# A change to a kernel

A Trainium2 kernel in raw Bass. Each change is traced through the code before it is run; then its result is given, and at the end why.

## The inputs

From the reference program:

~~~python
kernel_name = 'mk_decoder_postln_d2_seqx_r8_857a95'
~~~

The reference program's inputs, by name, type and shape:

~~~text
x: float32 [32, 128, 128]
ctx_1024: float32 [32, 77, 128]
L0_attn_Wp: float32 [128, 256]
L0_attn_bp: float32 [256]
L0_attn_g1: float32 [4, 256]
L0_attn_Whg: float32 [4, 256, 768]
L0_attn_bhg: float32 [4, 768]
L0_attn_Wo: float32 [4, 384, 256]
L0_attn_bo: float32 [4, 256]
L0_attn_g2: float32 [4, 256]
L0_attn_gf: float32 [256]
L0_attn_Wf: float32 [256, 128]
L0_attn_bf: float32 [128]
L0_xattn_Wq: float32 [128, 128]
L0_xattn_bq: float32 [128]
L0_xattn_Wk: float32 [128, 128]
L0_xattn_bk: float32 [128]
L0_xattn_Wv: float32 [128, 128]
L0_xattn_bv: float32 [128]
L0_xattn_Wo: float32 [128, 128]
L0_xattn_bo: float32 [128]
L0_xattn_w1: float32 [64, 3]
L0_xattn_b1: float32 [64]
L0_xattn_w2: float32 [64, 64]
L0_xattn_b2: float32 [64]
L0_xattn_w3: float32 [1, 64]
L0_xattn_b3: float32 [1]
L0_ffn_signatures_raw: float32 [64, 128]
L0_ffn_knot_values: float32 [8]
L0_ffn_temperature: float32 [1]
L0_ffn_compress_w1: float32 [128, 32]
L0_ffn_compress_b1: float32 [32]
L0_ffn_compress_w2: float32 [32, 2]
L0_ffn_compress_b2: float32 [2]
L0_ffn_spline_w1: float32 [64, 2, 16]
L0_ffn_spline_b1: float32 [64, 16]
L0_ffn_spline_w2: float32 [64, 16, 1]
L0_ffn_spline_b2: float32 [64, 1]
L0_ffn_directions: float32 [64, 128]
L0_ffn_norm_gamma: float32 [128]
L0_ffn_norm_beta: float32 [128]
L0_ffn_output_scale: float32 [1]
L1_attn_adaptive_scale: float32 [16]
L1_attn_Wq: float32 [1024, 128]
L1_attn_bq: float32 [1024]
L1_attn_Wk: float32 [1024, 128]
L1_attn_bk: float32 [1024]
L1_attn_Wv: float32 [1024, 128]
L1_attn_bv: float32 [1024]
L1_attn_Wo: float32 [128, 1024]
L1_attn_bo: float32 [128]
L1_attn_gamma: float32 [128]
L1_attn_beta: float32 [128]
L1_xattn_W_Q: float32 [128, 128]
L1_xattn_b_Q: float32 [128]
L1_xattn_W_K: float32 [128, 128]
L1_xattn_b_K: float32 [128]
L1_xattn_W_V: float32 [128, 128]
L1_xattn_b_V: float32 [128]
L1_xattn_W_O: float32 [128, 128]
L1_xattn_b_O: float32 [128]
L1_ffn_w_gate: float32 [128, 8]
L1_ffn_w_expert: float32 [128, 128]
L1_ffn_b_expert: float32 [128]
~~~

## The kernel

This version passes the check below. Parts that the changes do not touch are left out, as marked.

~~~python
from contextlib import ExitStack
import numpy as np
import concourse.bass as bass
from concourse import mybir
F32 = mybir.dt.float32
I32 = mybir.dt.int32
U32 = mybir.dt.uint32
ALU = mybir.AluOpType
ACT = mybir.ActivationFunctionType
AX = mybir.AxisListType
P = 128
B = 32
T = 128
# ... lines 14 to 16 left out
GROUP = GB * T
NG = NT // GROUP
# ... lines 19 to 25 left out
        self.sem = ctx.enter_context(nc.semaphore(name))
        self.per, self.weight, self.credits = per, weight, credits
    def after(self, i, k=1):
# ... lines 29 to 36 left out
    def sb(self, name, shape, dt=F32):
        return self.ctx.enter_context(self.nc.sbuf_tensor(f"{self.tag}_{name}", shape, dt))
    def ps(self, name, shape, dt=F32):
        return self.ctx.enter_context(self.nc.psum_tensor(f"{self.tag}_{name}", shape, dt))
    def count(self, name, per=1, weight=1, credits=0):
        c = Count(self.ctx, self.nc, f"{self.tag}_{name}", per, weight, credits)
        self.numbers.append(c.sem.num)
        return c
# ... lines 45 to 60 left out
        "mean": t.sb("mean", [P, P]),
        "centre": t.sb("centre", [P, P]),
        "eps": t.sb("eps", [P, 1]),
# ... lines 64 to 73 left out
            pool.memset(c["centre"][:, :], -1.0 / D).then_inc(cleared.sem, 1)
# ... lines 75 to 90 left out
KH = HID // P
# ... lines 92 to 94 left out
def min_gru(nc, const, xT, x, Wp, bp, g1, Whg, bhg, Wo, bo, g2, gf, Wf, bf):
    with ExitStack() as ctx:
        t = Tools(ctx, nc, "gru")
        U = 2
        QN = 2 * NL
# ... lines 100 to 116 left out
        sq = [t.sb(f"sq{u}", [P, KH, GROUP]) for u in range(U)]
# ... lines 118 to 121 left out
        inv = [t.sb(f"inv{u}", [P, GROUP]) for u in range(U)]
# ... lines 123 to 128 left out
        gain = t.sb("gain", [P, KH, GROUP])
# ... lines 130 to 150 left out
        inv_ready = lanes("inv_ready", QN)
# ... lines 152 to 176 left out
        ORDER = []
        waiting = [("pre_stat", 0, 0, 0, 0)]
        for l in range(NL):
            for u in range(U):
# ... lines 181 to 192 left out
                own = [[(kind, of, u, 0, 0) for kind in part] for part in extras]
# ... lines 194 to 212 left out
        def at(i, where):
# ... lines 214 to 228 left out
        with nc.Block() as block:
# ... lines 230 to 252 left out
            def _(pe):
                mm = nc.tensor.matmul
                pe.wait_ge(loaded[NL].sem, loaded[NL].after(0, 7))
                mm(ps_out[0][:, 0:1], const["centre"][:, :], bf_c[:, :], start=True, stop=True).then_inc(bias_mm.sem, 1)
# ... lines 257 to 327 left out
                        mm(ps_stat[u][:, :], const["mean"][:, :], sq[u][:, 0, :], start=True, stop=True).then_inc(end_stat[u].sem, 1)
                run(pe, step)
            @block.scalar
            def _(act):
# ... lines 332 to 339 left out
                def inverse(u, i, k, stat, ln, done, bias, scale, shift):
                    act.wait_ge(stat[u].sem, stat[u].after(i, k))
                    f(lnr[u][:, :], ps_stat[u][:, :], ACT.Ln, bias=bias, scale=scale).then_inc(ln[u].sem, 1)
                    act.wait_ge(ln[u].sem, ln[u].after(i, k))
                    f(inv[u][:, :], lnr[u][:, :], ACT.Exp, bias=shift, scale=-0.5).then_inc(done[u].sem, 1)
# ... lines 345 to 420 left out
            def _(dve):
# ... lines 422 to 454 left out
                def step(kind, i, u, l, c):
# ... lines 456 to 484 left out
                    elif kind == "gain":
                        q = 2 * l + 1
                        dve.wait_ge(inv_ready[u].sem, inv_ready[u].after(i, q + 1))
                        for m in range(KH):
                            v.tensor_scalar(gain[:, m, :], inv[u][:, :], INV_NORM_MAX, g2_c[:, l, m:m + 1], ALU.min, ALU.mult).then_inc(gain_ready[u].sem, 1)
                        dve.wait_ge(gain_ready[u].sem, gain_ready[u].after(i, (l + 1) * KH))
                        v.scalar_tensor_tensor(hidden(u, i), gain[:, :, :], 1.0, hidden(u, i), ALU.add, ALU.mult).then_inc(h_ready[u].sem, KH)
# ... lines 492 to 495 left out
                    elif kind == "end_out":
                        dve.wait_ge(end_inv[u].sem, end_inv[u].after(i, 2))
                        v.tensor_tensor(group_of(xT, i, u, U), total[u][:, :], inv[u][:, :], ALU.mult).then_inc(xT_ready[u].sem, 1)
# ... lines 499 to 501 left out
class Norm:
    def __init__(self, t, const, name, per, y, sq, logs, inv, bank, y_credits=0):
        self.const, self.y, self.sq, self.logs, self.inv, self.bank = const, y, sq, logs, inv, bank
        self.y_ready = t.count(f"{name}_y_ready", per, credits=y_credits)
        self.mean_ready = t.count(f"{name}_mean_ready", per)
        self.centred = t.count(f"{name}_centred", per)
# ... lines 508 to 510 left out
        self.inv_ready = t.count(f"{name}_inv_ready", per)
    def mean(self, nc, pe, i, n):
        pe.wait_ge(self.y_ready.sem, self.y_ready.after(i, n + 1))
        nc.tensor.matmul(self.bank[:, :], self.const["mean"][:, :], self.y[:, :], start=True, stop=True).then_inc(self.mean_ready.sem, 1)
    def variance(self, nc, pe, i, n):
        pe.wait_ge(self.sq_ready.sem, self.sq_ready.after(i, n + 1))
        nc.tensor.matmul(self.bank[:, :], self.const["mean"][:, :], self.sq[:, :], start=True, stop=True).then_inc(self.var_ready.sem, 1)
# ... lines 518 to 520 left out
    def square(self, nc, act, i, n):
        act.wait_ge(self.centred.sem, self.centred.after(i, n + 1))
        nc.scalar.activation(self.sq[:, :], self.y[:, :], ACT.Square).then_inc(self.sq_ready.sem, 1)
    def inverse(self, nc, act, i, n):
        act.wait_ge(self.var_ready.sem, self.var_ready.after(i, n + 1))
        nc.scalar.activation(self.logs[:, :], self.bank[:, :], ACT.Ln, bias=self.const["eps"][:, :]).then_inc(self.log_ready.sem, 1)
        act.wait_ge(self.log_ready.sem, self.log_ready.after(i, n + 1))
        nc.scalar.activation(self.inv[:, :], self.logs[:, :], ACT.Exp, scale=-0.5).then_inc(self.inv_ready.sem, 1)
# ... lines 529 to 531 left out
    def centre(self, nc, dve, i, n):
        dve.wait_ge(self.mean_ready.sem, self.mean_ready.after(i, n + 1))
        nc.vector.tensor_tensor(self.y[:, :], self.y[:, :], self.bank[:, :], ALU.subtract).then_inc(self.centred.sem, 1)
    def divide(self, nc, dve, i, n, out, done):
        dve.wait_ge(self.inv_ready.sem, self.inv_ready.after(i, n + 1))
        nc.vector.tensor_tensor(out, self.y[:, :], self.inv[:, :], ALU.mult).then_inc(done.sem, 1)
def group_of(xT, i, u, U):
    return xT[:, bass.ds(i * (U * GROUP) + u * GROUP, GROUP)]
def load_transposed(nc, const, tag, pairs, bank):
    with ExitStack() as ctx:
        t = Tools(ctx, nc, tag)
        loads, fills, first = [], [], 0
        for dst, src in pairs:
            n = max(1, dst.shape[1] // P)
            rows, cols = (P, P) if n > 1 else src.shape
# ... lines 547 to 554 left out
        with nc.Block() as block:
            def load(engine, which):
                for q in range(which, len(loads), 2):
                    at, n, src = loads[q]
                    if n == 1:
                        engine.dma_start(raw[0:src.shape[0], at, 0:src.shape[1]], src).then_inc(loaded[q].sem, DMA)
                    else:
                        tall = src.rearrange("(k p) d -> p k d", p=P) if src.shape[0] == n * P else src.rearrange("p (k d) -> p k d", d=P)
                        engine.dma_start(raw[:, at:at + n, :], tall).then_inc(loaded[q].sem, DMA)
# ... lines 564 to 591 left out
def cross_attention(nc, const, tag, xT, context, wq, bq, wk, bk, wv, bv, wo, bo, turn, temper=None):
    with ExitStack() as ctx:
        t = Tools(ctx, nc, tag)
        TILE4 = 4
        ROWS = P // TILE4
# ... lines 597 to 601 left out
        bias = {n: t.sb(f"b_{n}", [P, 1]) for n in "qko"}
# ... lines 603 to 621 left out
        sq = t.sb("sq", [P, GROUP])
        logs = t.sb("logs", [P, GROUP])
        inv = t.sb("inv", [P, GROUP])
# ... lines 625 to 645 left out
        centred = t.count("centred")
# ... lines 647 to 663 left out
        inv_ready = t.count("inv_ready")
# ... lines 665 to 689 left out
        ORDER = [("bo", 0, 0), ("bo_out", 0, 0)]
        for kind in ("context", "keys", "queries", "values"):
# ... lines 692 to 707 left out
        ORDER = [s for s in ORDER if 0 <= s[1] < (B if s[0] in PER_SEQ else NG)]
        MISC = {}
        for kind, n, _ in ORDER:
# ... lines 711 to 713 left out
        for kind, n, _ in ORDER:
# ... lines 715 to 721 left out
        with nc.Block() as block:
# ... lines 723 to 756 left out
            def _(dve):
# ... lines 758 to 763 left out
                nc.vector.tensor_reduce(mid[:, :], w["o"][:, :], AX.X, ALU.add).then_inc(centred.sem, 1)
                dve.wait_ge(centred.sem, 1)
                nc.vector.tensor_scalar(mid[:, :], mid[:, :], -1.0 / D, None, ALU.mult).then_inc(centred.sem, 1)
                dve.wait_ge(centred.sem, 2)
# ... lines 768 to 779 left out
        with nc.Block() as block:
# ... lines 781 to 787 left out
            def _(pe):
                mm, turn_ = nc.tensor.matmul, nc.tensor.transpose
# ... lines 790 to 793 left out
                for kind, n, c in ORDER:
                    if kind == "bo":
                        mm(ps_m[:, 0:1], const["mean"][:, :], bias["o"][:, :], start=True, stop=True).then_inc(misc_mm.sem, 1)
# ... lines 797 to 802 left out
                    elif kind == "keys":
                        misc(kind, n)
                        mm(ps_m[:, 0:GB * S], w["k"][:, :], cT[n % 2][:, :], start=True, stop=True).then_inc(misc_mm.sem, 1)
                    elif kind == "queries":
                        misc(kind, n)
                        mm(ps_m[:, :], w["q"][:, :], group(n), start=True, stop=True).then_inc(misc_mm.sem, 1)
# ... lines 809 to 813 left out
                    elif kind == "scores":
# ... lines 815 to 819 left out
                        for r in range(TILE4):
                            rows = slice(r * ROWS, (r + 1) * ROWS)
# ... lines 822 to 833 left out
                    elif kind == "attend":
# ... lines 835 to 838 left out
                        for part in range(2):
                            at = part * 2 * T + n % 2 * T
# ... lines 841 to 854 left out
                    elif kind == "t2":
                        misc(kind, n)
                        pe.wait_ge(g1_ready.sem, n + 1)
                        mm(ps_m[:, 0:GB * H], w2T[:, :], g1[:, :], start=True, stop=True).then_inc(misc_mm.sem, 1)
                    elif kind == "t3":
                        misc(kind, n)
                        pe.wait_ge(g2_ready.sem, n + 1)
                        mm(ps_m[:, 0:GB * H], w3b[:, :], g2[:, :], start=True, stop=True).then_inc(misc_mm.sem, 1)
                    elif kind == "mix":
                        misc(kind, n)
                        pe.wait_ge(o_ready.sem, 2 * n + 2)
                        mm(ps_m[:, :], w["o"][:, :], oT[n % 2][:, :], start=True, stop=True).then_inc(misc_mm.sem, 1)
                    elif kind == "var":
                        misc(kind, n)
                        pe.wait_ge(sq_ready.sem, n + 1)
                        mm(ps_m[:, :], const["mean"][:, :], sq[:, :], start=True, stop=True).then_inc(misc_mm.sem, 1)
            @block.scalar
            def _(act):
# ... lines 873 to 876 left out
                for kind, n, c in ORDER:
# ... lines 878 to 882 left out
                    elif kind == "keys_out":
# ... lines 884 to 888 left out
                        f(kT[n % 2][:, :], ps_m[:, 0:GB * S], ACT.Identity, bias=bias["k"][:, :]).then_inc(misc_free.sem, 1)
                    elif kind == "queries_out":
# ... lines 891 to 895 left out
                        f(q[n % 2][:, :], ps_m[:, :], ACT.Identity, bias=bias["q"][:, :]).then_inc(misc_free.sem, 1)
                    elif kind == "soft":
# ... lines 898 to 900 left out
                        f(e1[n % 2][:, :, :], dist[:, n % RING, :, :], ACT.Exp, scale=DK ** -0.5).then_inc(e1_ready.sem, 1)
                    elif kind == "t1_out":
                        misc("t1", n)
                        f(g1[:, :], ps_m[:, 0:GB * H], ACT.Gelu, bias=mb1[:, :]).then_inc(g1_ready.sem, 1)
                        act.wait_ge(g1_ready.sem, n + 1)
                        act.sem_inc(misc_free.sem, 1)
                    elif kind == "t2_out":
                        misc("t2", n)
                        f(g2[:, :], ps_m[:, 0:GB * H], ACT.Gelu, bias=mb2[:, :]).then_inc(g2_ready.sem, 1)
# ... lines 910 to 912 left out
                    elif kind == "rate":
# ... lines 914 to 916 left out
                        f(rt[:, :], lt[:, :], ACT.Exp, bias=half[:, :], scale=-1.0).then_inc(rt_ready.sem, 1)
                    elif kind == "exp":
                        if temper:
                            act.wait_ge(pre_ready.sem, n + 1)
                            f(probs[n % 2][:, :, :], probs[n % 2][:, :, :], ACT.Exp).then_inc(p_ready.sem, 1)
                        else:
# ... lines 923 to 925 left out
                            f(probs[n % 2][:, :, :], dist[:, n % RING, :, :], ACT.Exp, scale=DK ** -0.5).then_inc(p_ready.sem, 1)
# ... lines 927 to 931 left out
                    elif kind == "logs" and n % 2:
# ... lines 933 to 935 left out
                        f(logz[:, :], ps_a[:, 2 * T:], ACT.Ln, bias=const["tiny"][:, :]).then_inc(logz_ready.sem, 1)
                        act.wait_ge(logz_ready.sem, n // 2 + 1)
                        f(rz[:, :], logz[:, :], ACT.Exp, scale=-1.0).then_inc(rz_ready.sem, 1)
                    elif kind == "square":
                        act.wait_ge(y_ready.sem, n + 1)
                        f(sq[:, :], y[:, :], ACT.Square).then_inc(sq_ready.sem, 1)
                    elif kind == "var_out":
                        misc("var", n)
                        f(logs[:, :], ps_m[:, :], ACT.Ln, bias=const["eps"][:, :]).then_inc(logs_ready.sem, 1)
                        act.wait_ge(logs_ready.sem, n + 1)
                        act.sem_inc(misc_free.sem, 1)
                        f(inv[:, :], logs[:, :], ACT.Exp, scale=-0.5).then_inc(inv_ready.sem, 1)
# ... lines 948 to 987 left out
            def _(dve):
# ... lines 989 to 993 left out
                for kind, n, c in ORDER:
                    if kind == "bo_out":
                        misc("bo", n)
                        v.tensor_tensor(bias["o"][:, :], bias["o"][:, :], ps_m[:, 0:1], ALU.subtract).then_inc(misc_free.sem, 1)
# ... lines 998 to 1007 left out
                    elif kind == "scores":
# ... lines 1009 to 1015 left out
                        v.tensor_reduce(top, scored(), AX.X, ALU.max).then_inc(m_ready.sem, 1)
# ... lines 1017 to 1019 left out
                    elif kind == "sums":
# ... lines 1021 to 1025 left out
                        v.tensor_reduce(s2[:, n % GB, :], e1sq[n % 2][:, :, :], AX.X, ALU.add).then_inc(sums_ready.sem, 1)
# ... lines 1027 to 1031 left out
                    elif kind == "mean":
# ... lines 1033 to 1036 left out
                        v.tensor_reduce(ks[:, :], kT[n % 2][:, :].rearrange("p (b s) -> p b s", b=GB), AX.X, ALU.add).then_inc(qks_ready.sem, 1)
# ... lines 1038 to 1048 left out
                    elif kind == "scale" and n % 2:
# ... lines 1050 to 1052 left out
                        at = n // 2 % 2 * 2 * T
                        v.tensor_tensor(oT[n // GB % 2][:, at:at + 2 * T], ps_a[:, 0:2 * T], rz[:, :], ALU.mult).then_inc(o_ready.sem, 1)
                    elif kind == "mix_out":
# ... lines 1056 to 1058 left out
                        v.scalar_tensor_tensor(y[:, :], ps_m[:, :], bias["o"][:, 0:1], group(n), ALU.add, ALU.add).then_inc(y_ready.sem, 1)
                        dve.wait_ge(y_ready.sem, n + 1)
                        dve.sem_inc(misc_free.sem, 1)
                    elif kind == "divide":
                        dve.wait_ge(inv_ready.sem, n + 1)
                        v.tensor_tensor(group(n), y[:, :], inv[:, :], ALU.mult).then_inc(xT_ready.sem, 1)
        t.clear_counts()
class DoubleNorm:
    def __init__(self, t, const, name, per, y, sq, logs, inv, bank, gamma, beta, y_credits=0):
        self.own = Norm(t, const, f"{name}_own", per, y, sq, logs, inv, bank, y_credits)
        self.stream = Norm(t, const, f"{name}_str", per, y, sq, logs, inv, bank)
        self.gained = t.count(f"{name}_gained", per)
# ... lines 1071 to 1080 left out
    def gain(self, nc, dve, i, n, x):
        y = self.own.y[:, :]
        dve.wait_ge(self.own.inv_ready.sem, self.own.inv_ready.after(i, n + 1))
        nc.vector.scalar_tensor_tensor(y, y, self.gamma[:, 0:1], self.own.inv[:, :], ALU.mult, ALU.mult).then_inc(self.gained.sem, 1)
        dve.wait_ge(self.gained.sem, self.gained.after(i, n + 1))
        nc.vector.scalar_tensor_tensor(y, y, self.beta[:, 0:1], x, ALU.add, ALU.add).then_inc(self.stream.y_ready.sem, 1)
    def vector(self, nc, dve, i, n, x, out, done):
        self.own.centre(nc, dve, i, n)
        self.gain(nc, dve, i, n, x)
        self.stream.centre(nc, dve, i, n)
        self.stream.divide(nc, dve, i, n, out, done)
# ... lines 1092 to 1098 left out
TILES, CLUSTERS, TPC = 64, 8, 8
COMP, GRID, KNOTS = 32, 16, 8
def first_max_one_hot(link, v, g, top, cand, iota, n):
    wide = lambda a: a.unsqueeze(2).broadcast_to([P, B, n])
    link(v.tensor_reduce(top, g, AX.X, ALU.max))
    link(v.tensor_tensor(cand, g, wide(top), ALU.is_equal))
    link(v.scalar_tensor_tensor(cand, cand, -float(n), iota, ALU.mult, ALU.add))
    link(v.tensor_reduce(top, cand, AX.X, ALU.min))
    link(v.tensor_tensor(cand, cand, wide(top), ALU.is_equal))
def tile_ffn(nc, const, xT, raw, knots, temp, cw1, cb1, cw2, cb2, sw1, sb1, sw2, sb2, dirs, gamma, beta, scale):
    with ExitStack() as ctx:
        t = Tools(ctx, nc, "ffn")
        U = 2
        NP = NG // U
# ... lines 1113 to 1132 left out
        scale_c = t.sb("scale", [P, 1])
        gamma_c, beta_c = t.sb("gamma", [P, 1]), t.sb("beta", [P, 1])
# ... lines 1135 to 1138 left out
        hid = [t.sb(f"hid{u}", [COMP, GROUP]) for u in range(U)]
# ... lines 1140 to 1148 left out
        picked = t.sb("picked", [P, B, CLUSTERS, TPC])
        mine = t.sb("mine", [P, B, TPC])
        oh = [t.sb(f"oh{r}", [P, SEQS, TILES]) for r in range(2)]
        ohT = [t.sb(f"ohT{u}", [TILES, GROUP]) for u in range(U)]
        ohmT = [t.sb(f"ohmT{u}", [TILES, GROUP]) for u in range(U)]
        both = t.sb("both", [P, SEQS, 2, GRID])
        ha = t.sb("ha", [P, SEQS, GRID])
        mag = t.sb("mag", [P, SEQS])
        y, sq, logs, inv = ([t.sb(f"{name}{u}", [P, GROUP]) for u in range(U)] for name in ("y", "sq", "logs", "inv"))
        ps_t = [t.ps(f"turned{u}", [P, 512]) for u in range(U)]
        ps_r = t.ps("rows", [P, SEQS, P])
        ps_n = [t.ps(f"norm{u}", [P, 512]) for u in range(U)]
        ps_z = [t.ps(f"centred{u}", [P, 512]) for u in range(U)]
        ps_s = [ps_t[0][:, 0:GB * NS], ps_t[1][:, 0:GB * NS],
                ps_r[:, 0:GB, :].rearrange("p b n -> p (b n)")[:, 0:GB * NS], ps_r[:, GB:SEQS, :].rearrange("p b n -> p (b n)")[:, 0:GB * NS]]
        NB = len(ps_s)
        ps_comp = ps_z[0][:, 0:2 * B].rearrange("p (b n) -> p b n", n=2)
# ... lines 1166 to 1181 left out
        mine_ready = t.count("mine_ready")
        dirs_ready = t.count("dirs_ready")
        oh_ready = t.count("oh_ready")
        turned = [t.count(f"turned{u}") for u in range(U)]
        copied = [t.count(f"copied{u}") for u in range(U)]
        rowed = t.count("rowed")
        weighed = t.count("weighed")
        ohm_ready = t.count("ohm_ready")
        dired = [t.count(f"dired{u}") for u in range(U)]
        summed = [t.count(f"summed{u}") for u in range(U)]
        squared = [t.count(f"squared{u}") for u in range(U)]
        var_mm = [t.count(f"var_mm{u}") for u in range(U)]
        logged = [t.count(f"logged{u}") for u in range(U)]
        inv_ready = [t.count(f"inv_ready{u}") for u in range(U)]
# ... lines 1196 to 1208 stand in the diff
                USED[step] = sum(s[2] == step[2] for s in USED)
        def tokens(g):
            return xT[:, g * GROUP:(g + 1) * GROUP]
        with nc.Block() as block:
            @block.sync
            def _(sp):
# ... lines 1215 to 1220 left out
                for dst, src in ((dir_sb[:, :], dirs), (scale_c[:, :], scale.partition_broadcast(P)), (gamma_c[:, :], col(gamma)),
                                 (beta_c[:, :], col(beta)), (table[:, 0:2 * GRID], sw1.rearrange("n i g -> n (i g)")),
# ... lines 1223 to 1229 left out
            def _(pe):
                mm, turn = nc.tensor.matmul, nc.tensor.transpose
                ident = const["ident"]
                pe.wait_ge(raw_loaded.sem, DMA)
                turn(ps_z[1][:, 0:TILES], raw_in[:, :], ident[0:TILES, 0:TILES]).then_inc(sig_turned.sem, 1)
                pe.wait_ge(sig_ready.sem, 1)
                for g in range(NG):
                    if g >= NB:
                        pe.wait_ge(kept.sem, g - NB + 1)
                    for b in range(GB):
                        last = mm(ps_s[g % NB][:, b * NS:(b + 1) * NS], tokens(g)[:, b * T:(b + 1) * T], sig[:, :], start=True, stop=True)
                    last.then_inc(scored.sem, 1)
                def compress(g):
                    pe.wait_ge(hid_ready.sem, g + 1)
                    for b in range(GB):
                        last = mm(ps_comp[:, g * GB + b, :], hid[g % 2][:, b * T:(b + 1) * T], w2[:, :], start=True, stop=True)
                    last.then_inc(comp_mm.sem, 1)
                pe.wait_ge(mlp_loaded.sem, 4 * DMA)
                for g in range(NG):
                    if g >= 2:
                        compress(g - 2)
                    mm(ps_n[g % 2][0:COMP, :], w1[:, :], tokens(g), start=True, stop=True).then_inc(hid_mm.sem, 1)
# ... lines 1252 to 1254 left out
                for kind, p, u in ORDER:
                    if kind in ("turn", "turn_weighed"):
                        used = USED[kind, p, u]
                        if kind == "turn":
# ... lines 1259 to 1263 left out
                        for b in range(GB):
                            last = turn(ps_t[u][0:TILES, b * T:(b + 1) * T], oh[p % 2][:, u * GB + b, :], ident[:, :])
                        last.then_inc(turned[u].sem, 1)
                    elif kind == "rows":
                        pe.wait_ge(copied[u].sem, USED["turn", p, u] + 1)
                        if p:
                            pe.wait_ge(weighed.sem, p)
                        for b in range(GB):
                            last = mm(ps_r[:, u * GB + b, 0:TAB], ohT[u][:, b * T:(b + 1) * T], table[:, :], start=True, stop=True)
                        last.then_inc(rowed.sem, 1)
                    elif kind == "sum":
                        pe.wait_ge(copied[u].sem, USED["turn_weighed", p, u] + 1)
                        if p:
                            pe.wait_ge(logged[u].sem, 2 * p)
                        mm(ps_n[u][:, :], dir_sb[:, :], ohmT[u][:, :], start=True, stop=True).then_inc(dired[u].sem, 1)
                    elif kind in ("variance", "stream_variance"):
                        n = 2 * p + (kind == "stream_variance")
                        pe.wait_ge(squared[u].sem, n + 1)
                        if kind == "stream_variance":
                            pe.wait_ge(logged[u].sem, n)
                        mm(ps_n[u][:, :], const["mean"][:, :], sq[u][:, :], start=True, stop=True).then_inc(var_mm[u].sem, 1)
                    elif kind == "centre":
                        pe.wait_ge(gained[u].sem, p + 1)
                        if p:
                            pe.wait_ge(divided[u].sem, p)
                        mm(ps_z[u][:, :], const["centre"][:, :], y[u][:, :], start=True, stop=True).then_inc(centred[u].sem, 1)
            @block.scalar
            def _(act):
                f = nc.scalar.activation
                nc.scalar.preload_act_table_set(LN_EXP)
                e3 = e[:, :].rearrange("p (b n) -> p b n", n=8)
                act.wait_ge(nit_ready.sem, 1)
                for g in range(NG):
                    act.wait_ge(kept.sem, g + 1)
                    seqs = slice(g * GB, (g + 1) * GB)
                    f(e3[:, seqs, :], scores[:, seqs, 0:CLUSTERS], ACT.Exp, scale=nit[:, :]).then_inc(exp_done.sem, 1)
                for g in range(NG):
                    act.wait_ge(hid_mm.sem, g + 1)
                    if g >= 2:
                        act.wait_ge(comp_mm.sem, g - 1)
                    f(hid[g % 2][:, :], ps_n[g % 2][0:COMP, :], ACT.Gelu, bias=b1[:, :]).then_inc(hid_ready.sem, 1)
                act.wait_ge(comp_mm.sem, NG)
                for n in range(2):
                    f(comp[:, :, n:n + 1], ps_comp[:, :, n:n + 1], ACT.Tanh, bias=b2[:, n:n + 1]).then_inc(comp_ready.sem, 1)
                nc.scalar.preload_act_table_set(LN_EXP)
                act.wait_ge(mine_ready.sem, 1)
                f(e3, mine[:, :, :], ACT.Exp, scale=nit[:, :]).then_inc(exp_done.sem, 1)
                def inverse(u, n):
                    act.wait_ge(var_mm[u].sem, n + 1)
                    f(logs[u][:, :], ps_n[u][:, :], ACT.Ln, bias=const["eps"][:, :]).then_inc(logged[u].sem, 1)
                    act.wait_ge(logged[u].sem, n + 1)
                    f(inv[u][:, :], logs[u][:, :], ACT.Exp, scale=-0.5).then_inc(inv_ready[u].sem, 1)
                for kind, p, u in ORDER:
                    if kind in ("turn", "turn_weighed"):
                        act.wait_ge(turned[u].sem, USED[kind, p, u] + 1)
                        if kind == "turn" and p:
                            act.wait_ge(rowed.sem, U * (p - 1) + u + 1)
                        elif p:
                            act.wait_ge(dired[u].sem, p)
                        to = ohT if kind == "turn" else ohmT
                        f(to[u][:, :], ps_t[u][0:TILES, :], ACT.Copy).then_inc(copied[u].sem, 1)
                    elif kind == "square":
                        act.wait_ge(summed[u].sem, p + 1)
                        if p:
                            act.wait_ge(var_mm[u].sem, 2 * p)
                        f(sq[u][:, :], y[u][:, :], ACT.Square).then_inc(squared[u].sem, 1)
                    elif kind == "variance":
                        if p:
                            act.wait_ge(divided[u].sem, p)
                        inverse(u, 2 * p)
                    elif kind == "centre":
                        act.wait_ge(centred[u].sem, p + 1)
                        f(sq[u][:, :], ps_z[u][:, :], ACT.Square).then_inc(squared[u].sem, 1)
                    elif kind == "stream_variance":
                        act.wait_ge(gained[u].sem, p + 1)
                        inverse(u, 2 * p + 1)
            @block.vector
            def _(dve):
                v = nc.vector
                link = Chain(t, "chain", dve)
                dve.wait_ge(sig_turned.sem, 1)
                link(v.tensor_copy(rawT[:, :], ps_z[1][:, 0:TILES]))
                signs = sig[:, CLUSTERS:]
                link(v.tensor_scalar(q[:, :], rawT[:, :], 0.3, None, ALU.is_gt))
# ... lines 1348 to 1351 left out
                link(v.tensor_reduce(csum[:, :], signs.rearrange("p (c t) -> p c t", t=TPC), AX.X, ALU.add))
# ... lines 1353 to 1383 left out
                    link(v.tensor_tensor(gates[:, :], gates[:, :], inc[:, :], ALU.add))
                g3 = gates[:, :].rearrange("p (b n) -> p b n", n=8)
                dve.wait_ge(kept.sem, NG)
                dve.wait_ge(exp_done.sem, NG)
                calibrate()
# ... lines 1389 to 1395 stand in the diff
                v.tensor_scalar(dir_sb[:, :], dir_sb[:, :], dir_mean[:, 0:1], scale_c[0:TILES, 0:1], ALU.subtract, ALU.mult).then_inc(dirs_ready.sem, 1)
                dve.wait_ge(exp_done.sem, NG + 1)
                calibrate()
                first_max_one_hot(link, v, g3, top[:, :], local[:, :, :], iota[:, :, :], TPC)
                for kind, p, u in ORDER:
                    first = p * SEQS
                    if kind == "one_hot":
                        shape = [P, SEQS, CLUSTERS, TPC]
                        if p >= 2:
                            for w in range(U):
                                dve.wait_ge(turned[w].sem, USED["turn_weighed", p - 2, w] + 1)
# ... lines 1407 to 1409 left out
                    elif kind == "weigh":
# ... lines 1411 to 1416 left out
                        link(v.tensor_tensor(ha[:, :, :], ha[:, :, :], ps_r[:, :, 2 * GRID:3 * GRID], ALU.add))
                        link(v.scalar_tensor_tensor(ha[:, :, :], ha[:, :, :], 0.0, ps_r[:, :, 3 * GRID:4 * GRID], ALU.max, ALU.mult))
                        link(v.tensor_reduce(mag[:, :], ha[:, :, :], AX.X, ALU.add))
                        v.tensor_tensor(mag[:, :], mag[:, :], ps_r[:, :, 4 * GRID:TAB].rearrange("p b a -> p (b a)"), ALU.add).then_inc(weighed.sem, 1)
                        dve.wait_ge(weighed.sem, p + 1)
                        v.tensor_tensor(oh[p % 2][:, :, :], oh[p % 2][:, :, :], mag[:, :].unsqueeze(2).broadcast_to([P, SEQS, TILES]), ALU.mult).then_inc(ohm_ready.sem, 1)
                    elif kind == "sum":
                        dve.wait_ge(dired[u].sem, p + 1)
                        if p:
                            dve.wait_ge(centred[u].sem, p)
                        v.tensor_tensor(y[u][:, :], ps_n[u][:, :], tokens(p * U + u), ALU.add).then_inc(summed[u].sem, 1)
                    elif kind == "gain":
                        dve.wait_ge(inv_ready[u].sem, 2 * p + 1)
                        link(v.scalar_tensor_tensor(y[u][:, :], y[u][:, :], gamma_c[:, 0:1], inv[u][:, :], ALU.mult, ALU.mult))
                        v.scalar_tensor_tensor(y[u][:, :], y[u][:, :], beta_c[:, 0:1], tokens(p * U + u), ALU.add, ALU.add).then_inc(gained[u].sem, 1)
                    elif kind == "divide":
                        dve.wait_ge(inv_ready[u].sem, 2 * p + 2)
                        v.tensor_tensor(tokens(p * U + u), ps_z[u][:, :], inv[u][:, :], ALU.mult).then_inc(divided[u].sem, 1)
        t.clear_counts()
HD = 64
INNER = H * HD
PAIRS = H // 2
HALF = 4
def self_attention(nc, const, xT, scale, wq, bq, wk, bk, wv, bv, wo, bo, gamma, beta):
    with ExitStack() as ctx:
        t = Tools(ctx, nc, "self")
        HALVES = GB * 2
        w = {n: t.sb(f"w_{n}", [P, INNER]) for n in "qkvo"}
        bq_c, bk_c, sc_c = t.sb("bq", [P, PAIRS]), t.sb("bk", [P, PAIRS]), t.sb("scale", [P, PAIRS])
        bo_c, gamma_c, beta_c = t.sb("bo", [P, 1]), t.sb("gamma", [P, 1]), t.sb("beta", [P, 1])
        bv_row = t.sb("bv_row", [P, INNER])
        xs = t.sb("xs", [P, GROUP])
        qT, kT = t.sb("qT", [P, PAIRS, GROUP]), t.sb("kT", [P, PAIRS, GROUP])
# ... lines 1450 to 1456 left out
        oT = t.sb("oT", [P, PAIRS, GROUP])
        y, sq = t.sb("y", [P, GROUP]), t.sb("sq", [P, GROUP])
        logs, inv = t.sb("logs", [P, GROUP]), t.sb("inv", [P, GROUP])
# ... lines 1460 to 1462 left out
        ps_n = t.ps("norm", [P, 512])
# ... lines 1464 to 1466 left out
        with nc.Block() as block:
            @block.sync
            def _(sp):
                cols = lambda a: a.rearrange("(n p) -> p n", p=P)
                loads = [(bq_c[:, :], cols(bq)), (bk_c[:, :], cols(bk)), (bo_c[:, :], cols(bo)), (gamma_c[:, :], cols(gamma)),
                         (beta_c[:, :], cols(beta)), (bv_row[:, :], bv.partition_broadcast(P)),
                         (sc_c[0:HD, :], scale.rearrange("(c a) -> a c", a=2)[0:1, :].broadcast_to([HD, PAIRS])),
                         (sc_c[HD:P, :], scale.rearrange("(c a) -> a c", a=2)[1:2, :].broadcast_to([HD, PAIRS]))]
# ... lines 1475 to 1500 left out
        norm = DoubleNorm(t, const, "ln", 1, y, sq, logs, inv, ps_n, gamma_c, beta_c)
        def scored(lag, k):
            return [("scores_a", lag, k), ("scores_b", lag, k)]
        NORM_TENSOR = {0: [("own_mean", 1, 0)], 1: [("own_variance", 1, 0)], 3: [("mean", 1, 0)], 4: [("variance", 1, 0)]}
        NORM_SCALAR = {1: [("own_square", 1, 0)], 2: [("own_inverse", 1, 0)], 4: [("square", 1, 0)], 5: [("inverse", 1, 0)]}
        NORM_VECTOR = {0: [("own_centre", 1, 0)], 2: [("gain", 1, 0)], 3: [("centre", 1, 0)], 5: [("divide", 1, 0)]}
        ORDER = []
        for k in range(HALVES):
            ORDER.append(("turn", 0, k))
            ORDER += NORM_SCALAR.get(k, [])
            ahead = scored(0, k + 2) if k + 2 < HALVES else []
# ... lines 1512 to 1534 left out
        def at(i, where):
            return isinstance(i, int) and i == where
        with nc.Block() as block:
            @block.tensor
            def _(pe):
                mm, turn = nc.tensor.matmul, nc.tensor.transpose
                ident = const["ident"]
                def step(kind, i, k):
                    b, half = k // 2, k % 2
                    if kind == "project":
# ... lines 1545 to 1556 left out
                        mm(proj_bank(k)[:, :], wt[:, c * P:(c + 1) * P], xs[:, :], start=True, stop=True).then_inc(qk_mm[k % 2].sem, 1)
# ... lines 1558 to 1565 left out
                    elif kind in ("scores_a", "scores_b"):
# ... lines 1567 to 1574 left out
                        for j in range(part * 2, part * 2 + 2):
                            c = half * HALF + j
                            for e in range(2):
                                rows = slice(e * HD, (e + 1) * HD)
# ... lines 1579 to 1625 left out
            def _(act):
                f = nc.scalar.activation
                nc.scalar.preload_act_table_set(LN_EXP)
                def step(kind, i, k):
# ... lines 1630 to 1632 left out
                    elif kind == "project" and k % 2 == 0:
# ... lines 1634 to 1637 left out
                        if k < PAIRS:
                            f(qT[:, c, :], proj_bank(k)[:, :], ACT.Identity, bias=bq_c[:, c:c + 1], scale=sc_c[:, c:c + 1]).then_inc(qk_ready[0].sem, 1)
                        else:
                            f(kT[:, c, :], proj_bank(k)[:, :], ACT.Identity, bias=bk_c[:, c:c + 1]).then_inc(qk_ready[0].sem, 1)
                    elif kind == "scores_b":
# ... lines 1643 to 1646 left out
                        for e in range(2):
                            for j in range(HALF):
                                last = f(probs[k % 2][:, e, j, :], ps_s[k % 2][:, e, j * T:(j + 1) * T], ACT.Exp,
                                         bias=neg[k % 2][:, e, j:j + 1], accum_out=z[k % 2][:, e, j:j + 1])
# ... lines 1651 to 1661 left out
            def _(dve):
# ... lines 1663 to 1665 left out
                def step(kind, i, k):
# ... lines 1667 to 1681 left out
                    elif kind == "scores_b":
                        dve.wait_ge(s_mm.sem, s_mm.after(i, k + 1))
                        v.tensor_reduce(neg[k % 2][:, :, :], ps_s[k % 2][:, :, :].rearrange("p e (j t) -> p e j t", t=T), AX.X, ALU.max).then_inc(max_ready.sem, 1)
# ... lines 1685 to 1704 left out
                    elif kind == "mix":
                        dve.wait_ge(wo_mm.sem, wo_mm.after(i))
                        v.scalar_tensor_tensor(y[:, :], ps_n[:, :], bo_c[:, 0:1], group_of(xT, i, 0, 1), ALU.add, ALU.add).then_inc(norm.own.y_ready.sem, 1)
# ... lines 1708 to 1718 left out
def moe_ffn(nc, const, xT, w_gate, w_expert, b_expert, out):
    with ExitStack() as ctx:
        t = Tools(ctx, nc, "moe")
        U = 2
# ... lines 1723 to 1740 left out
        before = t.sb("before", [P, EXPERTS, B])
# ... lines 1742 to 1746 left out
        logs = [t.sb(f"logs{u}", [P, GB]) for u in range(U)]
        inv = [t.sb(f"inv{u}", [P, GB]) for u in range(U)]
# ... lines 1749 to 1781 left out
        with nc.Block() as block:
            @block.tensor
            def _(pe):
                mm, turn = nc.tensor.matmul, nc.tensor.transpose
# ... lines 1786 to 1827 left out
        with nc.Block() as block:
            @block.scalar
            def _(act):
                act.wait_ge(dist_ready.sem, 1)
                nc.scalar.activation(probs[:, :, :], probs[:, :, :], ACT.Exp).then_inc(exp_ready.sem, 1)
# ... lines 1833 to 1867 left out
        inv_ready = t.count("inv_ready", U)
        res_ready = t.count("res_ready", U, credits=U)
        stored = [t.count(f"stored{u}", 1, DMA, credits=1) for u in range(U)]
        with nc.Block() as block:
# ... lines 1872 to 1881 left out
            def _(act):
                f = nc.scalar.activation
                with act.Fori(0, ITER) as i:
                    for u in range(U):
                        nc.scalar.preload_act_table_set("natural_log_exp_and_others")
                        act.wait_ge(mv_ready.sem, mv_ready.after(i, u + 1))
                        f(logs[u][:, :], mv[u][:, :, 1:2].rearrange("p b a -> p (b a)"), ACT.Ln, bias=const["eps"][:, :]).then_inc(log_ready.sem, 1)
                        act.wait_ge(log_ready.sem, log_ready.after(i, u + 1))
                        f(inv[u][:, :], logs[u][:, :], ACT.Exp, scale=-0.5).then_inc(inv_ready.sem, 1)
            @block.vector
            def _(dve):
# ... lines 1893 to 1896 left out
                with dve.Fori(0, ITER) as i:
# ... lines 1898 to 1913 left out
                    for u in range(U):
                        dve.wait_ge(inv_ready.sem, inv_ready.after(i, u + 1))
# ... lines 1916 to 1925 left out
        const = constants(nc, ctx)
# ... lines 1927 to 1948 left out
~~~

## The check

Each version is built for the chip and then run in the instruction-level simulator with its race detector on. The run must end, and the outputs must be finite and agree with the reference within bounds. A version can fail by a data race, a semaphore race, a deadlock, NaN or inf, wrong values, a read of memory that it has not written, or a refusal by the build. The simulator fills memory that was never written with NaN and refuses most reads of bytes that still belong to an earlier tile. The race detector takes semaphore waits and drains, with what follows from them, as order. Queue order serves between TensorE's matmuls and transposes, except in the row-tile case below; on another engine it does not order a compute instruction's write after an earlier compute instruction's read, whatever the distance. It also counts as data races, when nothing orders them, two engines on one PSUM bank and 32-partition quadrant, reads included; two matmuls from different row tiles of one tiling mode into one bank and quadrant; and two Pool instructions in which different Q7 cores both read or both write the same 16 partitions, the cores being counted from each operand's start partition. A wait on an engine's compute instruction covers its earlier compute instructions. Most reads of SBUF or PSUM bytes last written under another tensor's name are refused, padding included.

## Change 1, to the kernel above

~~~diff
--- before.py
+++ after.py
@@ -1196,13 +1196,12 @@
         gained = [t.count(f"gained{u}") for u in range(U)]
         centred = [t.count(f"centred{u}") for u in range(U)]
         divided = [t.count(f"divided{u}") for u in range(U)]
-        PERIOD = 10.5
-        AT = (("one_hot", 0, 0), ("turn", 1, 0), ("turn", 1.5, 1), ("rows", 3, 0), ("rows", 3.5, 1), ("weigh", 10, 0),
-              ("turn_weighed", 13, 0), ("turn_weighed", 13.5, 1), ("sum", 15, 0), ("sum", 15.8, 1),
-              ("square", 16.5, 0), ("square", 17.2, 1), ("variance", 17.6, 0), ("variance", 18.4, 1), ("gain", 20, 0), ("gain", 21.5, 1),
-              ("centre", 21.6, 0), ("centre", 23.2, 1), ("stream_variance", 23.4, 0), ("stream_variance", 24.8, 1),
-              ("divide", 26, 0), ("divide", 27.4, 1))
-        ORDER = [(kind, p, u) for _, kind, p, u in sorted((p * PERIOD + at, kind, p, u) for p in range(NP) for kind, at, u in AT)]
+        SLOT = (("square", -1, 0), ("stream_variance", -2, 0), ("square", -1, 1), ("stream_variance", -2, 1),
+                ("weigh", 0, 0), ("variance", -1, 0), ("turn", 1, 0), ("variance", -1, 1), ("turn", 1, 1),
+                ("divide", -2, 0), ("divide", -2, 1), ("turn_weighed", 0, 0), ("turn_weighed", 0, 1),
+                ("gain", -1, 0), ("rows", 1, 0), ("gain", -1, 1), ("rows", 1, 1), ("one_hot", 2, 0),
+                ("sum", 0, 0), ("sum", 0, 1), ("centre", -1, 0), ("centre", -1, 1))
+        ORDER = [(kind, s + ahead, u) for s in range(-2, NP + 2) for kind, ahead, u in SLOT if 0 <= s + ahead < NP]
         USED = {}
         for step in ORDER:
             if step[0] in ("turn", "turn_weighed"):
@@ -1389,7 +1388,9 @@
                 first_max_one_hot(link, v, g3, top[:, :], cluster[:, :, :], iota[:, :, :], CLUSTERS)
                 link(v.tensor_tensor(picked[:, :, :, :], scores[:, :, CLUSTERS:].rearrange("p b (c j) -> p b c j", c=CLUSTERS),
                                      cluster[:, :, :].unsqueeze(3).broadcast_to([P, B, CLUSTERS, TPC]), ALU.mult))
-                v.tensor_reduce(mine[:, :, :], picked[:, :, :, :].rearrange("p b c j -> p b j c"), AX.X, ALU.add).then_inc(mine_ready.sem, 1)
+                link(v.tensor_tensor(picked[:, :, 0:4, :], picked[:, :, 0:4, :], picked[:, :, 4:8, :], ALU.add))
+                link(v.tensor_tensor(picked[:, :, 0:2, :], picked[:, :, 0:2, :], picked[:, :, 2:4, :], ALU.add))
+                v.tensor_tensor(mine[:, :, :], picked[:, :, 0, :], picked[:, :, 1, :], ALU.add).then_inc(mine_ready.sem, 1)
                 dve.wait_ge(table_loaded.sem, N_TABLE * DMA)
                 link(v.tensor_reduce(dir_mean[:, :], dir_sb[:, :], AX.X, ALU.add))
                 link(v.tensor_scalar(dir_mean[:, :], dir_mean[:, :], 1.0 / D, None, ALU.mult))
~~~

### Trace

1. Hunk by hunk.
   - Hunk 1 replaces the sorted `AT`/`PERIOD` table by `SLOT`, a software pipeline with `s` from -2 to NP+1. It alters `ORDER`, which PE, ACT and DVE all walk. It touches the sequencing of `ps_t`, `ps_r`, `ps_n`, `ps_z`, `oh`, `ohT`, `ohmT`, `y`, `sq`, `logs`, `inv` and their semaphores. No wait in the engine bodies is altered.
   - Hunk 2 replaces one `tensor_reduce` into `mine` by two linked in-place adds on `picked` and one add into `mine` carrying `mine_ready`.

2. Sizes. `hid` is `[COMP, GROUP]` and is filled from `ps_n[...][0:COMP, :]`, 512 wide, so GROUP = 512. With T = 128 that gives GB = 4, and B = 32 sequences give NG = 8 and NP = NG // U = 4. Hence p runs 0..3 and every `if p:` branch is met.

3. The new order by hand.
   - s=-2: one_hot 0.
   - s=-1: turn 0, rows 0, one_hot 1.
   - s=0: weigh 0, turn 1, turn_weighed 0, rows 1, one_hot 2, sum 0.
   - s=1: square 0, weigh 1, variance 0, turn 2, turn_weighed 1, gain 0, rows 2, one_hot 3, sum 1, centre 0.
   - s=2: square 1, stream_variance 0, weigh 2, variance 1, turn 3, divide 0, turn_weighed 2, gain 1, rows 3, sum 2, centre 1.
   - s=5, the last trip: stream_variance 3 and divide 3.

4. Does `USED` keep step with the new order? Per u it counts turn 0, turn 1, turn_weighed 0, turn 2, turn_weighed 1 and so on, in `ORDER`'s own sequence. PE increments `turned` and ACT increments `copied` in that sequence, so the counts agree. The PE waits in front of the transposes are left out, so those cannot be checked.

5. `oh` reuse: one_hot 2 waits `turned[w] >= USED["turn_weighed", 0, w] + 1` for each w. On PE turn_weighed 0 is slot 12 of s=0, and it feeds on weigh 0, which DVE runs earlier in the same s. DVE can therefore reach one_hot 2 and pass it.

6. `ohT`: ACT's turn 1 waits `rowed >= U * 0 + u + 1`; rows 0 of s=-1 gives 1 for u=0 and 2 for u=1. PE's rows 1 waits `weighed >= 1`, given by weigh 0 earlier in s=0. This closes.

7. `squared` and `var_mm` use fixed counts. ACT increments `squared` in the order square 0 (1), centre 0 (2), square 1 (3). PE's variance 0 wants 1, stream_variance 0 wants 2 and variance 1 wants 3. PE's `var_mm` order is variance 0 (s=1), stream_variance 0 (s=2, slot 2), variance 1 (s=2, slot 6), giving 1, 2, 3. Taken alone, these counts match.

8. ACT's square 1 at s=2 waits `var_mm[u] >= 2`, from PE's stream_variance 0, also at s=2. PE's wait there is `squared >= 2`, from ACT's centre 0 at s=1. No cycle arises from this pair by itself.

9. The PE "sum" step holds one more fixed count: `if p: pe.wait_ge(logged[u].sem, 2 * p)`. Which increments can supply it? `logged[u]` is incremented only in `inverse(u, n)` on ACT: variance p gives number 2p+1 and stream_variance p gives number 2p+2. For p=1 the wait is `logged[0] >= 2`, so it needs the Ln of stream_variance 0.

10. Where do the two stand in PE's own stream? sum 1 is slot 19 of s=1; stream_variance 0 is slot 2 of s=2. In general sum p is at s=p and stream_variance p-1 at s=p+1. In the old table sum 1 stood at 10.5 + 15 = 25.5 and stream_variance 0 at 23.4, so the wait was fed by an earlier PE step. The new table reverses this.

11. Following the wait. PE at sum 1, u=0 passes `copied`, then stops on `logged[0] >= 2`. ACT has done variance 0 in s=1, so `logged[0]` = 1. The second increment needs `inverse(0, 1)`, which begins `act.wait_ge(var_mm[u].sem, n + 1)`, that is `var_mm[0] >= 2`. The only matmul that gives it is PE's stream_variance 0, queued behind the stopped sum 1. The cycle is closed within PE's own instruction stream.

12. Can anything else raise `logged[0]`? ACT's next step after turn_weighed 1 is centre 0, waiting `centred[0] >= 1`; PE's centre 0 is slot 21, behind sum 1. DVE finishes gain 0 and one_hot 3, then waits at sum 1 for `dired[0] >= 2`, which is that same stopped matmul. `logged` is made by `t.count` with no credits and the PE wait takes the raw value 2, so no offset helps. All three engines stand still.

13. Would an earlier fault show before s=1 slot 19? `ps_n[0]`: sum 0 is read by DVE (`summed`), then ACT's square, then `squared >= 1` before variance 0 writes it, so that is ordered. `y`: gain 0 waits `inv_ready >= 1`, which follows ACT's square through `var_mm`. `inv`: one write and one read up to there. No race appears in the printed lines.

14. Hunk 2: each in-place add is wrapped in `link`, the chain also used for the neighbouring dependent operations. Folding 8 clusters to 4, 2 and 1 gives the sum over c, with `out` identical to in0 and in1 disjoint. `mine` is fully written, `[P, B, TPC]`, and `mine_ready` still counts 1 on the last instruction, before ACT's `act.wait_ge(mine_ready.sem, 1)`. All operands are SBUF fp32 tiles starting at partition 0. One cluster per token is non-zero, so rounding does not change the result.

15. Weighing. The fold is sound, and most fixed counts survive the reordering. The `2 * p` wait on `logged` in PE's sum does not: at p=1 it asks for an increment that depends on a later PE matmul, on every schedule. The forecast is a deadlock in `tile_ffn`, at PE's sum for p=1, u=0.

Verdict before the run: it deadlocks (chance of passing: 3 in 100).

### Result

The version deadlocked.

~~~text
DeadlockException: Deadlock detected!
simulate(): machine quiescent with 11 timeline(s) still parked — deadlock:
  Core 0: PE waits for ACT, ACT waits for PE.
  The program has branches, so an instruction said to be still to come may never run.
  Core 0: PE is stuck at I-8468 (Matmult, kernel.py:1277): ffn_logged0 (Sem168) is 1 and must be >= 2. ACT I-8685 (Activation, kernel.py:1312) would add 1, but comes 5 instructions after I-8677, where ACT is stuck; 6 more instructions would add to it.
  Core 0: ACT is stuck at I-8677 (Activation, kernel.py:1335): ffn_centred0 (Sem162) is 0 and must be >= 1. PE I-8473 (Matmult, kernel.py:1288) would add 1, but comes 3 instructions after I-8468, where PE is stuck; 3 more instructions would add to it.
  Core 0: SP is stuck at I-9133 (EventSemaphore, just before kernel.py:53): barrier_Pool_Activation_PE_DVE_SP_release (Sem97) is 0 and must be >= 1. PL I-9136 (EventSemaphore) would add 4, but comes 1 instruction after I-9135, where PL is stuck; 14 more instructions would add to it.
  Core 0: DVE is stuck at I-9034 (EventSemaphore, just before kernel.py:1428): ffn_dired0 (Sem248) is 1 and must be >= 2. PE I-8468 (Matmult, kernel.py:1277) would add 1, but PE is stuck at it; 2 more instructions would add to it.
  Core 0: PL is stuck 
~~~

## Trying a fix

Step 11 found this fault: PE's wait in sum 1 is the message's `ffn_logged0`, 1 where 2 is wanted. ACT stands on `ffn_centred0` and DVE on `ffn_dired0`, both fed behind it. The repair must give `ps_n` its guards in the new order: Ln of variance p-1 before sum p, DVE's read of sum p+1 before stream_variance p, and Ln of stream_variance p-1 before variance p.

~~~diff
--- before.py
+++ after.py
@@ -1274,11 +1274,13 @@
                         pe.wait_ge(copied[u].sem, USED["turn_weighed", p, u] + 1)
                         if p:
-                            pe.wait_ge(logged[u].sem, 2 * p)
+                            pe.wait_ge(logged[u].sem, 2 * p - 1)
                         mm(ps_n[u][:, :], dir_sb[:, :], ohmT[u][:, :], start=True, stop=True).then_inc(dired[u].sem, 1)
                     elif kind in ("variance", "stream_variance"):
                         n = 2 * p + (kind == "stream_variance")
                         pe.wait_ge(squared[u].sem, n + 1)
+                        if n:
+                            pe.wait_ge(logged[u].sem, n)
                         if kind == "stream_variance":
-                            pe.wait_ge(logged[u].sem, n)
+                            pe.wait_ge(summed[u].sem, min(p + 2, NP))
                         mm(ps_n[u][:, :], const["mean"][:, :], sq[u][:, :], start=True, stop=True).then_inc(var_mm[u].sem, 1)
                     elif kind == "centre":
~~~

Sum p now asks for the Ln of variance p-1, which stands earlier in the same trip. The two added guards, on `logged` and `summed`, are fed by steps earlier in the order, so no new cycle arises; `min` covers the last p, which has no later sum. The printed waits for `sq`, `y`, `inv`, `logs` and `ps_z` still fit. The risk is in the left-out waits before the transposes and in one_hot and weigh. Chance of passing: 88 in 100.

The patched version passed the check.

The patched version passed: with `2 * p - 1` and the guards on `logged` and `summed`, PE no longer waits on work behind itself, and `ps_n` stays ordered. That cures the fault and keeps the whole of `SLOT`; each guard orders accesses to the bank of its `ps_n[u]`. It was not run on a chip. No run tested either guard, or the fold of `picked`, alone, and no other printed place needs mending.

## Why change 1 failed

The rule comes from the code and the message: a wait cannot be fed by work queued behind it. Before the change the old table put stream_variance p-1 ahead of sum p on PE, so `2 * p` was fed, and that one wait also kept variance p behind the last Ln. The Trainium skill's page on debugging hangs lists an unsatisfiable set of semaphore waits as a cause, so a chip would hang too (not run).

The trace in hindsight. The forecast was right. Steps 9 to 12 decided it, and they hold; the run bears out the deadlock at PE's sum for p=1, u=0.

Steps 7, 8 and 13 match counts and look for races only up to the stop. They do not ask what orders `ps_n` later, where stream_variance p follows DVE's read of sum p+1 and variance p follows the Ln of stream_variance p-1. The patched version adds a wait for each.

Step 4 rightly left the hidden waits before the transposes open. The patched version keeps hunk 2's fold of `picked` as it was, and it passed with it.

To carry over. When a step table is reordered while the waits stay, recheck every wait on a fixed count against the new order, above all one whose count spans two kinds of step, such as `2 * p`. Check that no increment it needs depends on an instruction queued behind the wait, and that each shared bank's new previous reader is still waited for.
